# A change to a kernel

A Trainium2 kernel in raw Bass. Each change is traced through the code before it is run; then its result is given, and at the end why.

## The inputs

The reference program's inputs, by name, type and shape:

~~~text
L0_attn_x: float32 [16, 512, 128]
L0_attn_Wq: float32 [128, 128]
L0_attn_Wk: float32 [32, 128]
L0_attn_Wv: float32 [32, 128]
L0_attn_Wo: float32 [128, 128]
L0_attn_q_gain: float32 [16]
L0_attn_pair_mix: float32 [8, 2, 2]
L0_ffn_router_w: float32 [8, 128]
L0_ffn_w_gate: float32 [8, 256, 128]
L0_ffn_w_up: float32 [8, 256, 128]
L0_ffn_w_down: float32 [8, 128, 256]
~~~

## The kernel

This version passes the check below. Parts that the changes do not touch are left out, as marked.

~~~python
from contextlib import ExitStack
import concourse.bass as bass
import numpy as np
from concourse import mybir
F32 = mybir.dt.float32
F32R = mybir.dt.float32r
BF16 = mybir.dt.bfloat16
I32 = mybir.dt.int32
U32 = mybir.dt.uint32
ALU = mybir.AluOpType
ACT = mybir.ActivationFunctionType
AX = mybir.AxisListType
P = 128
SEQS, SEQ = 16, 512
DIM, HEADS, KV, HD = 128, 16, 4, 8
J = HEADS // KV
WIN = 32
CH = P // WIN
TPS = SEQ // P
NT = SEQS * TPS
TOK = SEQS * SEQ
QF, KF = HEADS * HD, KV * HD
RF = QF + KF
PF = 2 * RF + KF
EXP, FF = 8, 256
CAP = TOK + P
SLACK = EXP * (P - 1) // P
NB = 2 * NT + SLACK + 1
JITTER = 2.0 * 0.01
RT_OPS = 17
SPARE = 8
ROWS = EXP * CAP + SPARE * P
CELLS = SEQS * EXP
U = 8
RMS_EPS, LN_EPS = 1e-6, 1e-5
NEG = -1.7e38
assert NB % U == 0 and KF == WIN and QF == P
(L_XHAT, L_PROJ, L_RMS, L_TR, L_KBD, L_SMAX, L_ST, L_PV, L_OUT) = (2, 3, 4, 5, 6, 7, 8, 9, 10)
(L_WO, L_NB2, L_XN2, L_TX2, L_RT, L_RANK, L_SCAT) = (11, 12, 13, 14, 15, 17, 21)
PRO = 24
(B_LOAD, B_BT, B_GU, B_HT, B_DN, B_STORE) = (0, 2, 3, 4, 5, 6)
C_FIRST = 4
class At:
    def __init__(self, i, c):
        self.i, self.c = i, c
    def live(self, n):
        return not isinstance(self.i, int) or 0 <= U * self.i + self.c < n
    @property
    def n(self):
        return self.i * U + self.c
    def mod(self, m):
        return self.c % m
    def per(self, m):
        return self.i * (U // m) + self.c // m
def wait(eng, sem, value):
    if not isinstance(value, int) or value > 0:
        eng.wait_ge(sem, value)
def apart(eng, passed):
    eng.sem_inc(passed, 1)
def run(eng, chain, per, q, at=0):
    count = [at]
    def link(ins):
        count[0] += 1
        ins.then_inc(chain, 1)
        eng.wait_ge(chain, q * per + count[0])
    return link
def steps(eng, total, pro, end, body):
    for s in range(pro):
        body(lambda lag, s=s: At(s // U, s % U - lag))
    with eng.Fori(pro // U, end // U) as i:
        for u in range(U):
            body(lambda lag, u=u: At(i, u - lag))
    for s in range(end, total):
        body(lambda lag, s=s: At(s // U, s % U - lag))
def kernel_body(nc, x, w_proj, rope, gain, wo_self, wo_pair, mix_self, mix_pair, w_router,
                w_gu, w_dn, ident_in, ident16_in, kvmask_in, oneblk_in, smq_in, smk_in, stsel_in,
                stmask_in, tri_in, region_in, cells_in, out):
    xs_dram = nc.dram_tensor("expert_in", (ROWS, DIM), F32, kind="Internal").ap()
    ys_dram = nc.dram_tensor("expert_out", (NB * P, DIM), F32, kind="Internal").ap()
    v_dram = nc.dram_tensor("v_rows", (TOK, KF), F32, kind="Internal").ap()
    x_v = x.rearrange("(t p) d -> p t d", p=P)
    out_v = out.rearrange("(t p) d -> p t d", p=P)
    with ExitStack() as ctx:
        def sb(name, shape, dt=F32):
            return ctx.enter_context(nc.sbuf_tensor(name, shape, dt))
        def sem(name):
            return ctx.enter_context(nc.semaphore(name))
# ... lines 88 to 95 left out
        wdn = sb("wdn", [P, EXP, 2, DIM])
        ident, ident16 = sb("ident", [P, P]), sb("ident16", [P, P], BF16)
        kvmask = sb("kvmask", [P, 2, KV, WIN])
        oneblk = sb("oneblk", [P, KF])
# ... lines 100 to 103 left out
        region = sb("region", [P, EXP])
        cells = sb("cells", [P, 2 * CELLS + 2 + EXP + NB])
        zero = sb("zero", [P, DIM])
        xa = sb("xa", [P, NT, DIM])
        st1, mv1 = sb("st1", [P, TPS, 6]), sb("mv1", [P, 2, TPS, 2])
        ln1, rs1, nb1 = sb("ln1", [P, 2, TPS]), sb("rs1", [P, 2, TPS]), sb("nb1", [P, 2, TPS])
        st2, mv2 = sb("st2", [P, TPS, 6]), sb("mv2", [P, 2, TPS, 2])
        ln2, rs2, nb2 = sb("ln2", [P, 2, TPS]), sb("rs2", [P, 2, TPS]), sb("nb2", [P, 2, TPS])
        xh, xhT = sb("xh", [P, 4, DIM]), sb("xhT", [P, 4, P])
        sq, ss = sb("sq", [P, 4, RF]), sb("ss", [P, 4, RF // HD])
# ... lines 114 to 145 left out
        tabs, tail = sb("tabs", [1, 2 * P], I32), sb("tail", [1, EXP], I32)
        digits, packed = sb("digits", [1, NB // U, U]), sb("packed", [1, NB // U], I32)
        summed = sb("summed", [1, NB // U])
        xb, xbT = sb("xb", [P, 4, DIM]), sb("xbT", [P, 4, P])
        sil, h, hT = sb("sil", [P, 2, FF]), sb("h", [P, 4, FF]), sb("hT", [P, 4, FF])
        yb = sb("yb", [P, 4, DIM])
        ga = sb("ga", [P, 8, 2, DIM])
        acc, oo = sb("acc", [P, 2, DIM]), sb("oo", [P, 4, DIM])
        chb = ctx.enter_context(nc.psum_tensor("chb", [P, CH, 512], F32))
        pp, pv, tp, pm = (ctx.enter_context(nc.psum_tensor(n, [P, 512], F32))
                          for n in ("pp", "pv", "tp", "pm"))
        tp16 = tp[0:2 * CH * KV, P:P + P // 2].bitcast(BF16)
        LG, PREF, TOT = P, P + TPS * EXP, P + 2 * TPS * EXP
        c_attn, c_moe, c_mem, c_tab, c_zero = (sem(n) for n in (
            "const_attn", "const_moe", "const_mem", "const_tab", "const_zero"))
        passed = sem("passed")
        x_in, v_saved, v_in = sem("x_in"), sem("v_saved"), sem("v_in")
        chain, rt_chain, rk_chain, tb_chain = (sem(n) for n in ("dve_chain", "rt_chain", "rk_chain", "tb_chain"))
        rec_ok, mh_ok, acc_ok = sem("rec_ok"), sem("mh_ok"), sem("acc_ok")
        ln1_stats, act_ln, rstd1, nb1_ok = sem("ln1_stats"), sem("act_ln"), sem("rstd1"), sem("nb1_ok")
        ln2_stats, rstd2, nb2_ok = sem("ln2_stats"), sem("rstd2"), sem("nb2_ok")
        xh_ok, tx_done, xhT_ok, proj_done = sem("xh_ok"), sem("tx_done"), sem("xhT_ok"), sem("proj_done")
# ... lines 168 to 172 left out
        ty_done, yT_ok, wo_done, x2_ok = sem("ty_done"), sem("yT_ok"), sem("wo_done"), sem("x2_ok")
# ... lines 174 to 179 left out
        xb_in = [sem(f"xb_in{n}") for n in range(4)]
        yb_out = [sem(f"yb_out{n}") for n in range(4)]
        bt_done, xbT_ok, gu_done, sil_ok, h_ok = (sem(n) for n in ("bt_done", "xbT_ok", "gu_done", "sil_ok", "h_ok"))
# ... lines 183 to 186 left out
        bt_ps, dn_ps = (tp, pm), (pp, pv)
        block = ctx.enter_context(nc.Block())
        @block.sync
        def _(sp):
            def load_x(q):
                sp.dma_start(xa[:, bass.ds(q * TPS, TPS), :],
                             x_v[:, bass.ds(q * TPS, TPS), :]).then_inc(x_in, 16)
# ... lines 194 to 232 left out
            def addr(b):
                return sp.value_load(tabs[0:1, bass.ds(b, 1)], min_val=0, max_val=ROWS - P)
            def load(b):
                at = addr(b.n)
                wait(sp, bt_done, b.n - 3)
                sp.dma_start(xb[:, b.mod(4), :], xs_dram[bass.ds(at, P), :])\
                  .then_inc(xb_in[b.mod(4)], 16)
            def store(b):
                sp.wait_ge(yb_ok, b.n + 1)
                sp.dma_start(ys_dram[bass.ds(b.n * P, P), :], yb[:, b.mod(4), :])\
                  .then_inc(yb_out[b.mod(4)], 16)
            def slot(at, only=None):
                b = at(B_LOAD)
                if b.live(NB):
                    load(b)
                b = at(B_STORE)
                if b.live(NB):
                    store(b)
            def store_out(k, par):
                sp.wait_ge(comb_ok, k + 2)
                apart(sp, passed)
                sp.dma_start(out_v[:, bass.ds(k, 2), :], oo[:, 2 * par:2 * par + 2, :])\
                  .then_inc(stored[par], 16)
            def turn(i, first=None, second=None):
                for u in range(U):
                    slot(lambda lag, u=u: At(i, u - lag))
                    if u == 2 and second is not None:
                        store_out(second * TPS + 2, 1)
                    if u == 6 and first is not None:
                        store_out(first * TPS, 0)
            turn(0)
            with sp.Fori(1, C_FIRST) as i:
                turn(i)
            turn(C_FIRST, 0)
            with sp.Fori(C_FIRST + 1, NB // U) as i:
                turn(i, i - C_FIRST, i - C_FIRST - 1)
            for s in range(NB, NB + B_STORE):
                slot(lambda lag, s=s: At(s // U, s % U - lag))
            in_b = NB // U - C_FIRST
            store_out((in_b - 1) * TPS + 2, 1)
            with sp.Fori(in_b, SEQS) as m:
# ... lines 274 to 278 left out
        def _(act):
            for dst, src in ((ident, ident_in), (wp, w_proj), (tab, rope), (gn, gain), (wos, wo_self),
                             (wop, wo_pair), (mixs, mix_self), (mixp, mix_pair), (wr, w_router),
                             (ident16, ident16_in), (kvmask, kvmask_in), (oneblk, oneblk_in),
# ... lines 283 to 290 left out
            def step(at):
# ... lines 292 to 323 left out
                    if t.mod(4) == 0:
                        wait(act, v_saved, (t.per(4) - 1) * 16)
                    nc.scalar.copy(vtok[:, t.mod(8), :], pp[:, 2 * RF:PF]).then_inc(v_ok, 1)
                t = at(L_XHAT)
                if t.live(NT):
                    v, par = t.mod(4), t.mod(8) // 4
                    act.wait_ge(nb1_ok, t.per(4) + 1)
                    wait(act, tx_done, t.n - 3)
                    nc.scalar.activation(xh[:, v, :], xa[:, t.n, :], ACT.Identity, scale=rs1[:, par, v:v + 1],
                                         bias=nb1[:, par, v:v + 1]).then_inc(xh_ok, 1)
                t = at(L_KBD)
                if t.live(NT):
                    act.wait_ge(kbd_ok, t.n + 1)
                    nc.scalar.copy(kbdr[:, t.mod(4), :, :, :, :], kbd[:, t.mod(4), :, :, :, :]).then_inc(kbdr_ok, 1)
                for half in range(2):
                    t = at(L_XN2 + half)
                    if t.live(NT) and t.mod(4) == 3:
                        par = t.mod(8) // 4
                        act.wait_ge(nb2_ok, t.per(4) + 1)
                        wait(act, scat[par], t.per(8) * 2 * TPS * 16)
                        for v in (2 * half, 2 * half + 1):
                            last = nc.scalar.activation(xn2[:, TPS * par + v, :], xa[:, t.n - 3 + v, :], ACT.Identity,
                                                        scale=rs2[:, par, v:v + 1], bias=nb2[:, par, v:v + 1])
                        last.then_inc(xn2_ok, 1)
                for lag, u, stats, mv, ln, rs, done in ((1, 0, ln1_stats, mv1, ln1, rs1, rstd1),
                                                        (L_NB2, 3, ln2_stats, mv2, ln2, rs2, rstd2)):
                    t = at(lag)
                    if t.live(NT) and t.mod(4) == u:
                        par, q = t.mod(8) // 4, t.per(4)
                        act.wait_ge(stats, 2 * (q + 1))
                        nc.scalar.activation(ln[:, par, :], mv[:, par, :, 1], ACT.Ln, bias=LN_EPS).then_inc(done, 1)
                        act.wait_ge(done, 2 * q + 1)
                        nc.scalar.activation(rs[:, par, :], ln[:, par, :], ACT.Exp, scale=-0.5).then_inc(done, 1)
                t = at(L_ST)
                if t.live(NT):
                    r = t.mod(2)
                    wait(act, pv_done, t.n - 1)
                    for half in range(2):
                        act.wait_ge(st_done, 2 * t.n + half + 1)
                        if t.mod(4) == 0 and half == 0:
                            nc.scalar.activation(pT[:, r, 0, 0:P], chb[:, 0, 0:P], ACT.Exp)
                            last = nc.scalar.activation(pT[:, r, 1, :], chb[:, 1, 0:2 * P], ACT.Exp)
                        else:
                            two = slice(2 * half, 2 * half + 2)
                            last = nc.scalar.activation(pT[:, r, two, :], chb[:, two, 0:2 * P], ACT.Exp)
                        last.then_inc(exp_ok, 1)
                t = at(L_SMAX)
                if t.live(NT):
                    act.wait_ge(tm_done, t.n + 1)
                    wait(act, st_done, 2 * t.n - 2)
                    nc.scalar.copy(stmov[0:2 * CH * KV, t.mod(2), :, :],
                                   tp16.unsqueeze(1).to_broadcast([2 * CH * KV, 2, P])).then_inc(stm_ok, 1)
                t = at(L_OUT)
                if t.live(NT):
                    act.wait_ge(ty_done, t.n + 1)
                    wait(act, wo_done, t.n - 1)
                    nc.scalar.copy(yT[:, t.mod(2), :], tp[:, 2 * P:3 * P]).then_inc(yT_ok, 1)
                t = at(L_RT + 1)
                if t.live(NT) and t.mod(4) == 3:
                    act.wait_ge(dd_ok, t.per(4) + 1)
                    nc.scalar.activation(ee[:, :, :, :], dd[:, :, :, :], ACT.Exp).then_inc(ee_ok, 1)
                t = at(L_TX2)
                if t.live(NT) and t.mod(4) == 3:
                    act.wait_ge(tx2_done, t.per(4) + 1)
                    wait(act, lg_done, t.per(4))
                    nc.scalar.copy(xn2T[:, :, :], tp[:, :].rearrange("p (v n) -> p v n", v=TPS)).then_inc(xn2T_ok, 1)
            act.wait_ge(c_mem, 1)
            steps(act, NT + L_SCAT + 1, PRO, NT, step)
            def slot(at):
                b = at(B_BT)
                if b.live(NB):
                    act.wait_ge(bt_done, b.n + 1)
                    wait(act, gu_done, b.n - 3)
                    nc.scalar.copy(xbT[:, b.mod(4), :], bt_ps[b.mod(2)][:, 0:P]).then_inc(xbT_ok, 1)
                b = at(B_HT)
                if b.live(NB):
                    act.wait_ge(ht_done, b.n + 1)
                    wait(act, dn_done, b.n - 3)
                    nc.scalar.copy(hT[:, b.mod(4), :], chb[:, 2 + b.mod(2), 0:FF]).then_inc(hT_ok, 1)
                b = at(B_GU)
                if b.live(NB):
                    act.wait_ge(gu_done, b.n + 1)
                    wait(act, h_ok, b.n - 1)
                    nc.scalar.activation(sil[:, b.mod(2), :], chb[:, b.mod(2), 0:FF], ACT.Silu).then_inc(sil_ok, 1)
            act.preload_act_table_set("silu_and_others")
            steps(act, NB + B_STORE, U, NB, slot)
        @block.tensor
        def _(pe):
            pe.wait_ge(c_attn, 20 * 16)
            pe.wait_ge(c_mem, 3)
            def step(at):
                t = at(L_SMAX)
                if t.live(NT):
# ... lines 417 to 419 left out
                    for pair in range(2):
                        wait(pe, exp_ok, 2 * t.n - 3 + pair)
                        rows = slice(pair * 2 * WIN, (pair + 1) * 2 * WIN)
                        both_chunks = [(c, P if r == 0 and c == 0 else 2 * P) for c in (2 * pair, 2 * pair + 1)]
                        for c, w in both_chunks:
                            nc.tensor.matmul(chb[:, c, 0:w], smq[:, :], smk[:, 0:w], start=True, stop=False)
                        for c, w in both_chunks:
                            k = kbdr[rows, r, c % 2, :, :, :].rearrange("p a b c -> p (a b c)")
                            last = nc.tensor.matmul(chb[:, c, 0:w], qr[rows, r, :], k[:, 0:w],
                                                    start=False, stop=True)
                        last.then_inc(smax_done, 1)
                t = at(L_PROJ)
                if t.live(NT):
                    pe.wait_ge(xh_ok, t.n + 1)
                    b = at(L_TX2 + 1)
                    if b.live(NT) and b.mod(4) == 3:
                        pe.wait_ge(xn2T_ok, b.per(4) + 1)
                    b = at(L_OUT + 1)
                    if b.live(NT):
                        pe.wait_ge(yT_ok, b.n + 1)
                    b = at(L_SMAX + 1)
                    if b.live(NT):
                        pe.wait_ge(stm_ok, b.n + 1)
                    nc.tensor.transpose(tp[:, 0:P], xh[:, t.mod(4), :], ident[:, :]).then_inc(tx_done, 1)
                t = at(L_RT)
                if t.live(NT) and t.mod(4) == 3:
                    pe.wait_ge(xn2T_ok, t.per(4) + 1)
                    b = at(L_WO + 1)
                    if b.live(NT):
                        pe.wait_ge(x2_ok, b.n + 1)
                    b = at(L_RANK + 2)
                    if b.live(NT):
                        pe.wait_ge(rank_read, b.per(4) + 1)
                    for v in range(TPS):
                        last = nc.tensor.matmul(pm[:, LG + v * EXP:LG + (v + 1) * EXP], xn2T[:, v, :], wr[:, :],
                                                start=True, stop=True)
                    last.then_inc(lg_done, 1)
                t = at(L_WO)
                if t.live(NT):
                    pe.wait_ge(yT_ok, t.n + 1)
                    b = at(L_RANK + 1)
                    if b.live(NT) and b.mod(4) == 3:
                        pe.wait_ge(rank_read, b.per(4) + 1)
                    b = at(L_RT)
                    if b.live(NT) and b.mod(4) == 3:
                        pe.wait_ge(lg_read, b.per(4) + 1)
                    nc.tensor.matmul(pm[:, 0:DIM], yT[:, t.mod(2), :], wo[:, :], start=True, stop=True)\
                      .then_inc(wo_done, 1)
                t = at(L_PROJ)
                if t.live(NT):
                    pe.wait_ge(xhT_ok, t.n + 1)
                    wait(pe, t12_ok, t.n)
                    nc.tensor.matmul(pp[:, 0:PF], xhT[:, t.mod(4), :], wp[:, :], start=True, stop=True)\
                      .then_inc(proj_done, 1)
                t = at(L_ST)
                if t.live(NT):
# ... lines 476 to 479 left out
                    for pair in range(2):
# ... lines 481 to 485 left out
                        rows = slice(pair * 2 * WIN, (pair + 1) * 2 * WIN)
                        both_chunks = [(c, 1 if r == 0 and c == 0 else 2) for c in (2 * pair, 2 * pair + 1)]
                        for c, halves in both_chunks:
                            nc.tensor.matmul(chb[:, c, 0:halves * P], stsel[:, c, :], mov[:, 0:halves * P],
                                             start=True, stop=False)
                        for c, halves in both_chunks:
                            for half in range(halves):
                                last = nc.tensor.matmul(chb[:, c, half * P:(half + 1) * P], k[rows, c % 2, half, :],
                                                        qk[rows, r, 0:QF], start=False, stop=(half == halves - 1))
                        last.then_inc(st_done, 1)
                t = at(L_RANK)
                if t.live(NT) and t.mod(4) == 3:
                    pe.wait_ge(both_ok, t.per(4) + 1)
                    b = at(L_WO)
                    pe.wait_ge(x2_ok, b.n + 1 if b.live(NT) else NT)
                    pref = pm[:, PREF:PREF + TPS * EXP].rearrange("p (v e) -> p v e", v=TPS)
                    m = both[:, t.mod(8) // 4, :, :]
                    nc.tensor.matmul(pm[:, PREF:PREF + TPS * EXP], tri[:, 0, :], m.rearrange("p v e -> p (v e)"),
                                     start=True, stop=False, skip_group_check=True)
                    for v in range(TPS - 1):
                        n = TPS - 1 - v
                        nc.tensor.matmul(pref[:, v + 1:TPS, :], tri[:, 1, :],
                                         m[:, v, :].unsqueeze(1).to_broadcast([P, n, EXP]),
                                         start=False, stop=(v == TPS - 2), skip_group_check=True)
                    for v in range(TPS):
                        last = nc.tensor.matmul(pm[:, TOT:TOT + EXP], tri[:, 1, :], m[:, v, :], start=False,
                                                stop=(v == TPS - 1), skip_group_check=True)
                    last.then_inc(rank_done, 1)
                t = at(L_SMAX)
                if t.live(NT):
# ... lines 516 to 519 left out
                    else:
                        b = at(L_OUT + 1)
                        if b.live(NT):
                            pe.wait_ge(yT_ok, b.n + 1)
                    nc.tensor.transpose(tp16, mm[:, t.mod(2), :, :].rearrange("p a b -> p (a b)"), ident16[:, :])\
                      .then_inc(tm_done, 1)
                t = at(L_PV)
                if t.live(NT):
# ... lines 528 to 531 left out
                    for what in range(2):
                        for half in range(2):
                            for c in range(CH):
                                first = t.mod(4) == 0 and c == 0
                                if half == 1 and first:
                                    continue
                                if what == 1:
# ... lines 539 to 541 left out
                                else:
                                    lhs = vext[:, r, c - 1, :] if c else vext[:, r - 1, CH - 1, :]
                                last = nc.tensor.matmul(pv[c * WIN:(c + 1) * WIN, what * P:(what + 1) * P], lhs,
                                                        pT[:, t.mod(2), c, half * P:(half + 1) * P],
                                                        start=(half == 0), stop=(half == 1 or first),
# ... lines 547 to 549 left out
                if t.live(NT):
# ... lines 551 to 555 left out
                    if b.live(NT):
                        pe.wait_ge(yT_ok, b.n + 1)
                    nc.tensor.transpose(tp[:, 2 * P:3 * P], y[:, t.mod(2), :], ident[:, :]).then_inc(ty_done, 1)
                t = at(L_TX2)
                if t.live(NT) and t.mod(4) == 3:
                    par = t.mod(8) // 4
                    pe.wait_ge(xn2_ok, 2 * (t.per(4) + 1))
# ... lines 563 to 568 left out
                    for v in range(TPS):
                        last = nc.tensor.transpose(tp[:, v * P:(v + 1) * P], xn2[:, TPS * par + v, :], ident[:, :])
                    last.then_inc(tx2_done, 1)
            steps(pe, NT + L_SCAT + 1, PRO, NT, step)
            pe.wait_ge(cols_ok, 1)
            for n in range(4):
                last = nc.tensor.transpose(pm[0:1, n * P:(n + 1) * P], cols[:, n:n + 1], ident[:, :])
            last.then_inc(colsT_done, 1)
            pe.wait_ge(tabs_ok, 1)
            pe.wait_ge(c_moe, 32)
            def experts(i):
                return pe.value_load(packed[0:1, bass.ds(i, 1)], min_val=0, max_val=EXP ** U - 1)
            def slot(at, expert, load=None):
                b = at(B_GU)
                if b.live(NB):
                    e = expert(b)
                    pe.wait_ge(xbT_ok, b.n + 1)
                    wait(pe, h_ok, b.n - 1)
                    nc.tensor.matmul(chb[:, b.mod(2), :], xbT[:, b.mod(4), :], wgu[:, e, :],
                                     start=True, stop=True).then_inc(gu_done, 1)
                if load:
                    load()
                b = at(B_HT)
                if b.live(NB):
                    pe.wait_ge(h_ok, b.n + 1)
                    wait(pe, hT_ok, b.n - 1)
                    for k in range(2):
                        last = nc.tensor.transpose(chb[:, 2 + b.mod(2), k * P:(k + 1) * P],
                                                   h[:, b.mod(4), k * P:(k + 1) * P], ident[:, :])
                    last.then_inc(ht_done, 1)
                b = at(B_DN)
                if b.live(NB):
                    e = expert(b)
                    pe.wait_ge(hT_ok, b.n + 1)
                    wait(pe, yb_ok, b.n - 1)
                    for k in range(2):
                        last = nc.tensor.matmul(dn_ps[b.mod(2)][:, 0:DIM], hT[:, b.mod(4), k * P:(k + 1) * P],
                                                wdn[:, e, k, :], start=(k == 0), stop=(k == 1))
                    last.then_inc(dn_done, 1)
                b = at(B_BT)
                if b.live(NB):
                    pe.wait_ge(xb_in[b.mod(4)], (b.per(4) + 1) * 16)
                    wait(pe, xbT_ok, b.n - 1)
                    nc.tensor.transpose(bt_ps[b.mod(2)][:, 0:P], xb[:, b.mod(4), :], ident[:, :]).then_inc(bt_done, 1)
            def turn(i, first, second, upto=U):
                words = {}
                if first:
                    words[-1] = experts(i - 1)
                def expert(b):
                    return words[b.c // U] // EXP ** b.mod(U) % EXP
                def load():
                    words[0] = experts(i)
                for u in range(upto):
                    slot(lambda lag, u=u: At(i, u - lag), expert, load if second and u == 1 else None)
            turn(0, False, True)
            with pe.Fori(1, NB // U) as i:
                turn(i, True, True)
            turn(NB // U, True, False, B_STORE)
        @block.vector
        def _(dve):
            nc.vector.memset(qk[:, :, :], 0.0).then_inc(chain, 1)
            nc.vector.memset(zero[:, :], 0.0).then_inc(chain, 1)
            dve.wait_ge(chain, 2)
            nc.vector.memset(vext[:, :, :, :], 0.0).then_inc(c_mem, 1)
            dve.wait_ge(c_attn, 20 * 16)
            for u in range(TPS):
                for n in range(2):
                    nc.vector.tensor_tensor(tab[:, u, n, 0:QF], tab[:, u, n, 0:QF], gn[:, :], ALU.mult)
# ... lines 637 to 639 left out
            nc.vector.scalar_tensor_tensor(out=wo[:, :], in0=wos[:, :], scalar=mixs[:, 0:1], in1=wor[:, :],
                                           op0=ALU.mult, op1=ALU.add).then_inc(c_mem, 1)
            def stats(st, mv, t0, par, done, q):
                for v in range(TPS):
                    last = nc.vector.bn_stats(st[:, v, :], xa[:, t0 + v, :])
                last.then_inc(done, 1)
                dve.wait_ge(done, 2 * q + 1)
                apart(dve, passed)
                for v in range(TPS):
                    last = nc.vector.bn_aggr(mv[:, par, v, :], st[:, v, :])
                last.then_inc(done, 1)
            first_slot = cells[:, 0:CELLS]
            step_expert = cells[:, CELLS:2 * CELLS]
# ... lines 653 to 655 left out
            def over_experts(a):
                return a.unsqueeze(2).to_broadcast([P, TPS, EXP])
            def one_hot(link, k, par):
                link(nc.vector.scalar_tensor_tensor(
                    out=iw[:, :, :], in0=dd[:, k, :, :], scalar=0.0,
                    in1=order.unsqueeze(1).to_broadcast([P, TPS, EXP]), op0=ALU.is_ge, op1=ALU.mult))
                link(nc.vector.tensor_reduce(mi[:, :], iw[:, :, :], AX.X, ALU.max))
                link(nc.vector.tensor_tensor(oh[:, par, k, :, :], iw[:, :, :], over_experts(mi[:, :]), ALU.is_equal))
            def choose(t):
                q, par = t.per(4), t.mod(8) // 4
                link = run(dve, rt_chain, RT_OPS, q)
                dve.wait_ge(lg_read, q + 1)
                link(nc.vector.scalar_tensor_tensor(out=ab[:, :, :], in0=lg[:, :, :], scalar=-1.0,
                                                    in1=lg[:, :, :], op0=ALU.mult, op1=ALU.max))
                link(nc.vector.tensor_reduce(m12[:, 0, :], lg[:, :, :], AX.X, ALU.max))
                link(nc.vector.tensor_tensor(dd[:, 0, :, :], lg[:, :, :], over_experts(m12[:, 0, :]), ALU.subtract))
                one_hot(link, 0, par)
                link(nc.vector.scalar_tensor_tensor(out=ms[:, :, :], in0=oh[:, par, 0, :, :], scalar=NEG,
                                                    in1=lg[:, :, :], op0=ALU.mult, op1=ALU.add))
                link(nc.vector.tensor_reduce(m12[:, 1, :], ms[:, :, :], AX.X, ALU.max))
                wait(dve, ee_ok, q)
                nc.vector.tensor_tensor(dd[:, 1, :, :], ms[:, :, :], over_experts(m12[:, 1, :]), ALU.subtract)\
                  .then_inc(dd_ok, 1)
                dve.wait_ge(dd_ok, q + 1)
            def choose_more(t):
                q, par = t.per(4), t.mod(8) // 4
                link = run(dve, rt_chain, RT_OPS, q, 8)
                one_hot(link, 1, par)
                wait(dve, rank_done, q - 1)
                nc.vector.tensor_tensor(both[:, par, :, :], oh[:, par, 0, :, :], oh[:, par, 1, :, :], ALU.add)\
                  .then_inc(both_ok, 1)
                for k in range(2):
                    link(nc.vector.tensor_tensor(ff[:, k, :, :], ab[:, :, :], over_experts(m12[:, k, :]), ALU.max))
                link(nc.vector.scalar_tensor_tensor(out=ff[:, :, :, :], in0=ff[:, :, :, :], scalar=JITTER,
                                                    in1=dd[:, :, :, :], op0=ALU.mult, op1=ALU.add))
            def weigh(t):
                q, par = t.per(4), t.mod(8) // 4
                link = run(dve, rt_chain, RT_OPS, q, RT_OPS - 3)
                dve.wait_ge(ee_ok, q + 1)
                link(nc.vector.scalar_tensor_tensor(out=keep[:, :, :, :], in0=ff[:, :, :, :], scalar=0.0,
                                                    in1=ee[:, :, :, :], op0=ALU.is_ge, op1=ALU.mult))
                link(nc.vector.tensor_reduce(sums[:, :, :], keep[:, :, :, :], AX.X, ALU.add))
                link(nc.vector.reciprocal(w12[:, bass.ds(t.n - 3, TPS), :].rearrange("p v k -> p k v"), sums[:, :, :]))
            def slots(t):
                q, par = t.per(4), t.mod(8) // 4
                link = run(dve, rk_chain, 3, q)
                dve.wait_ge(rank_done, q + 1)
                nc.vector.tensor_tensor(base[:, q + 1, :], base[:, q, :], pm[:, TOT:TOT + EXP], ALU.add)
                nc.vector.tensor_tensor(rk[:, :, :], pm[:, PREF:PREF + TPS * EXP].rearrange("p (v e) -> p v e", v=TPS),
                                        base[:, q, :].unsqueeze(1).to_broadcast([P, TPS, EXP]), ALU.add)\
                  .then_inc(rank_read, 1)
                dve.wait_ge(rank_read, q + 1)
                link(nc.vector.tensor_tensor(prod[:, :, :, :], oh[:, par, :, :, :],
                                             rk[:, :, :].unsqueeze(1).to_broadcast([P, 2, TPS, EXP]), ALU.mult))
                link(nc.vector.tensor_reduce(slotf[:, :, :], prod[:, :, :, :], AX.X, ALU.add))
                link(nc.vector.tensor_copy(slot_all[:, q, :].rearrange("p (v k) -> p k v", k=2), slotf[:, :, :]))
                wait(dve, scat[par], t.per(8) * 2 * TPS * 16)
                nc.vector.tensor_copy(slot_r[:, par, :, :], slotf[:, :, :]).then_inc(slot_ok, 1)
            def step(at):
                t = at(L_RT)
                if t.live(NT) and t.mod(4) == 3:
                    dve.wait_ge(lg_done, t.per(4) + 1)
                    wait(dve, rt_chain, t.per(4) * RT_OPS)
# ... lines 719 to 721 left out
                if t.live(NT):
                    r = t.mod(2)
                    def chunk_max(c0, c1, halves):
                        src = chb[:, c0:c1, 0:halves * P].rearrange("p c (h g k) -> p c g h k", h=halves, g=KV)
                        dst = mx[:, r, c0 * KV:c1 * KV].rearrange("p (c g) -> p c g", g=KV)
                        return nc.vector.tensor_reduce(dst, src, AX.XY, ALU.max)
                    dve.wait_ge(smax_done, 2 * t.n + 1)
                    if t.mod(4) == 0:
                        chunk_max(0, 1, 1)
                        chunk_max(1, 2, 2).then_inc(max_ok, 1)
                    else:
                        chunk_max(0, 2, 2).then_inc(max_ok, 1)
                    dve.wait_ge(smax_done, 2 * t.n + 2)
                    chunk_max(2, 4, 2).then_inc(max_ok, 1)
                    dve.wait_ge(max_ok, 2 * t.n + 2)
                    wait(dve, tm_done, t.n - 1)
                    nc.vector.tensor_scalar(mm[:, r, 0, :], mx[:, r, :], -1.0, None, ALU.mult).then_inc(mh_ok, 1)
                    dve.wait_ge(mh_ok, t.n + 1)
                    nc.vector.scalar_tensor_tensor(out=mm[:, r, 1, :], in0=mx[:, r, :], scalar=-1.0,
                                                   in1=mm[:, r, 0, :], op0=ALU.mult, op1=ALU.subtract)\
                      .then_inc(mm_ok, 1)
                t = at(L_WO)
                if t.live(NT):
                    dve.wait_ge(wo_done, t.n + 1)
                    nc.vector.tensor_tensor(xa[:, t.n, :], xa[:, t.n, :], pm[:, 0:DIM], ALU.add).then_inc(x2_ok, 1)
                    if t.mod(4) == 3:
                        dve.wait_ge(x2_ok, t.n + 1)
                        apart(dve, passed)
                        stats(st2, mv2, t.n - 3, t.mod(8) // 4, ln2_stats, t.per(4))
                t = at(L_OUT)
                if t.live(NT):
                    dve.wait_ge(pv_done, t.n + 1)
                    nc.vector.transpose(nd[:, :], pv[:, 0:2 * P]).then_inc(nd_ok, 1)
                    dve.wait_ge(nd_ok, t.n + 1)
                    nc.vector.reciprocal(rec[:, :], nd[:, P:2 * P].rearrange("p (h d) -> p h d", d=HD)[:, :, 0])\
                      .then_inc(rec_ok, 1)
                    dve.wait_ge(rec_ok, t.n + 1)
                    wait(dve, ty_done, t.n - 1)
                    nc.vector.tensor_tensor(y[:, t.mod(2), :].rearrange("p (h d) -> p h d", d=HD),
                                            nd[:, 0:P].rearrange("p (h d) -> p h d", d=HD),
                                            rec[:, :].unsqueeze(2).to_broadcast([P, HEADS, HD]), ALU.mult)\
                      .then_inc(y_ok, 1)
                t = at(L_RT)
                if t.live(NT) and t.mod(4) == 3:
                    choose(t)
                t = at(L_RT + 1)
                if t.live(NT) and t.mod(4) == 3:
                    choose_more(t)
                t = at(L_RANK)
                if t.live(NT) and t.mod(4) == 3:
                    weigh(t)
                    slots(t)
                t = at(L_TR)
                if t.live(NT):
                    dve.wait_ge(t4_ok, t.n + 1)
                    wait(dve, st_done, 2 * t.n - 6)
                    wait(dve, kprev_ok, t.n - 2)
                    nc.vector.transpose(qk[:, t.mod(4), 0:RF], t4[:, t.mod(4), :]).then_inc(tr_ok, 1)
                t = at(L_PROJ)
                if t.live(NT):
                    r = t.mod(4)
                    dve.wait_ge(v_ok, t.n + 1)
                    wait(dve, t3_ok, t.n - 3)
                    nc.vector.tensor_tensor(t1[:, r, :], pp[:, 0:RF], tab[:, r, 0, :], ALU.mult)
                    nc.vector.tensor_tensor(t2[:, r, :], pp[:, RF:2 * RF], tab[:, r, 1, :], ALU.mult)\
                      .then_inc(t12_ok, 1)
                    dve.wait_ge(sq_ok, t.n + 1)
                    wait(dve, rms_ok, t.n - 3)
                    nc.vector.tensor_reduce(ss[:, r, :], sq[:, r, :].rearrange("p (h d) -> p h d", d=HD),
                                            AX.X, ALU.add).then_inc(ss_ok, 1)
                t = at(0)
                if t.live(NT) and t.mod(4) == 0:
                    dve.wait_ge(x_in, (t.per(4) + 1) * 16)
                    stats(st1, mv1, t.n, t.mod(8) // 4, ln1_stats, t.per(4))
                for lag, u, mv, rs, nb, ready, done in ((1, 0, mv1, rs1, nb1, rstd1, nb1_ok),
                                                        (L_NB2, 3, mv2, rs2, nb2, rstd2, nb2_ok)):
                    t = at(lag)
                    if t.live(NT) and t.mod(4) == u:
                        par = t.mod(8) // 4
                        dve.wait_ge(ready, 2 * (t.per(4) + 1))
                        nc.vector.scalar_tensor_tensor(out=nb[:, par, :], in0=mv[:, par, :, 0], scalar=-1.0,
                                                       in1=rs[:, par, :], op0=ALU.mult, op1=ALU.mult).then_inc(done, 1)
            steps(dve, NT + L_SCAT + 1, PRO, NT, step)
            link = run(dve, tb_chain, 0, 0)
            nc.vector.tensor_copy(tail[0:1, :], base[0:1, SEQS, :]).then_inc(tail_ok, 1)
            link(nc.vector.tensor_tensor(cnt[:, :], base[:, 1:, :].rearrange("p g e -> p (g e)"), first_slot,
                                         ALU.subtract))
            link(nc.vector.tensor_scalar(cnt_i[:, :], cnt[:, :], float(P - 1), None, ALU.add))
            link(nc.vector.tensor_scalar(cnt_i[:, :], cnt_i[:, :], P.bit_length() - 1, None, ALU.arith_shift_right))
            link(nc.vector.tensor_copy(cb[:, :], cnt_i[:, :]))
            nc.vector.memset(start[:, 0:EXP], 0.0)
            link(nc.vector.tensor_copy(start[:, EXP:CELLS], cb[:, 0:CELLS - EXP]))
            link(nc.vector.tensor_tensor(nblk[:, :], cb[:, :], start[:, :], ALU.subtract))
            def running(a, to, unit, op):
                shift, turn = unit, 0
                while shift < CELLS:
                    b = to[turn % 2]
                    nc.vector.tensor_copy(b[:, 0:shift], a[:, 0:shift])
                    link(nc.vector.tensor_tensor(b[:, shift:CELLS], a[:, shift:CELLS], a[:, 0:CELLS - shift], op))
                    a, shift, turn = b, 2 * shift, turn + 1
                return a
            ends = running(nblk, cum, 1, ALU.add)
            link(nc.vector.tensor_tensor(cnt[:, :], cb[:, :], ends[:, :], ALU.subtract))
            nc.vector.tensor_scalar(off[:, CELLS:CELLS + 1], ends[:, CELLS - 1:CELLS], -float(P), float(EXP * CAP),
                                    ALU.mult, ALU.add)
            link(nc.vector.scalar_tensor_tensor(out=off[:, 0:CELLS], in0=cnt[:, :], scalar=float(P), in1=first_slot,
                                                op0=ALU.mult, op1=ALU.add))
# ... lines 829 to 845 left out
            nc.vector.tensor_copy(tabs[0:1, :], pm[0:1, 0:2 * P])
            link(nc.vector.tensor_tensor(digits[0:1, :, :].rearrange("p i u -> p (i u)"), pm[0:1, 2 * P:2 * P + NB],
                                         powers, ALU.mult))
            link(nc.vector.tensor_reduce(summed[0:1, :], digits[0:1, :, :], AX.X, ALU.add))
# ... lines 850 to 862 left out
            def slot(at):
                b = at(B_GU)
                if b.live(NB):
                    dve.wait_ge(sil_ok, b.n + 1)
                    wait(dve, ht_done, b.n - 3)
                    nc.vector.tensor_tensor(h[:, b.mod(4), :], sil[:, b.mod(2), :], chb[:, b.mod(2), FF:2 * FF],
                                            ALU.mult).then_inc(h_ok, 1)
                b = at(B_DN)
                if b.live(NB):
                    dve.wait_ge(dn_done, b.n + 1)
                    wait(dve, yb_out[b.mod(4)], b.per(4) * 16)
                    nc.vector.tensor_copy(yb[:, b.mod(4), :], dn_ps[b.mod(2)][:, 0:DIM]).then_inc(yb_ok, 1)
            def combine(m, r):
                k = m * 8 + r
                dve.wait_ge(gath[r], (m + 1) * 32)
                wait(dve, comb_ok, k - 1)
                nc.vector.scalar_tensor_tensor(out=acc[:, r % 2, :], in0=ga[:, r, 0, :], scalar=w12[:, k, 0:1],
                                               in1=xa[:, k, :], op0=ALU.mult, op1=ALU.add).then_inc(acc_ok, 1)
                dve.wait_ge(acc_ok, k + 1)
                wait(dve, stored[r % 4 // 2], (m * 2 + r // 4) * 16)
                nc.vector.scalar_tensor_tensor(out=oo[:, r % 4, :], in0=ga[:, r, 1, :], scalar=w12[:, k, 1:2],
                                               in1=acc[:, r % 2, :], op0=ALU.mult, op1=ALU.add).then_inc(comb_ok, 1)
            def turn(i, m=None, half=0):
                for u in range(U):
                    slot(lambda lag, u=u: At(i, u - lag))
                    if m is not None and u % 2:
                        combine(m, half * TPS + u // 2)
            turn(0)
# ... lines 891 to 893 left out
            turn(C_FIRST + 1, 0, 1)
            in_b = (NB // U - C_FIRST) // 2
            with dve.Fori(1, in_b) as m:
                for half in range(2):
                    turn(m * 2 + C_FIRST + half, m, half)
            turn(NB // U - 1, in_b, 0)
            for s in range(NB, NB + B_STORE):
                slot(lambda lag, s=s: At(s // U, s % U - lag))
            for r in range(TPS, 2 * TPS):
                combine(in_b, r)
# ... lines 904 to 990 left out
def _constants():
# ... lines 992 to 997 left out
    rope = np.stack([np.concatenate([np.tile(m, (1, HEADS)), np.tile(m, (1, KV)) * HD ** 0.5], 1)
# ... lines 999 to 1002 left out
    spread = parity[:, :, None] * np.tile(kv, (CH, 1))[:, None, :]
# ... lines 1004 to 1006 left out
    smq[:WIN] = np.tile(np.eye(WIN), (1, J))
    smk[:WIN] = np.concatenate([np.tile(cur, (1, KV)), np.tile(old, (1, KV))], 1)
# ... lines 1009 to 1012 left out
    stsel[2 * CH * KV:2 * CH * KV + WIN] = np.tile(np.eye(WIN)[:, None, None, :], (1, CH, KV, 1))
    stmask = np.zeros((P - 2 * CH * KV, 2, P))
    stmask[:WIN] = np.stack([np.tile(cur.T, (1, J)), np.tile(old.T, (1, J))], 1)
    cell_e = np.tile(np.arange(EXP), SEQS)
# ... lines 1017 to 1033 left out
def kernel(**inputs):
# ... lines 1035 to 1040 left out
    for name, a in given.items():
        a = np.ascontiguousarray(a)
        arrays[name] = a
        args[name] = nc.dram_tensor(name, a.shape, mybir.dt.from_np(a.dtype), kind="ExternalInput").ap()
    out = nc.dram_tensor("out", (TOK, DIM), F32, kind="ExternalOutput").ap()
# ... lines 1046 to 1049 left out
~~~

## The check

Each version is built for the chip and then run in the instruction-level simulator with its race detector on. The run must end, and the outputs must be finite and agree with the reference within bounds. A version can fail by a data race, a semaphore race, a deadlock, NaN or inf, wrong values, a read of memory that it has not written, or a refusal by the build. The simulator fills memory that was never written with NaN and refuses most reads of bytes that still belong to an earlier tile.

## Change 1, to the kernel above

~~~diff
--- before.py
+++ after.py
@@ -36,7 +36,7 @@
 NEG = -1.7e38
 assert NB % U == 0 and KF == WIN and QF == P
 (L_XHAT, L_PROJ, L_RMS, L_TR, L_KBD, L_SMAX, L_ST, L_PV, L_OUT) = (2, 3, 4, 5, 6, 7, 8, 9, 10)
-(L_WO, L_NB2, L_XN2, L_TX2, L_RT, L_RANK, L_SCAT) = (11, 12, 13, 14, 15, 17, 21)
+(L_WO, L_NB2, L_XN2, L_TX2, L_RT, L_RANK, L_SCAT) = (11, 12, 13, 14, 15, 16, 20)
 PRO = 24
 (B_LOAD, B_BT, B_GU, B_HT, B_DN, B_STORE) = (0, 2, 3, 4, 5, 6)
 C_FIRST = 4
@@ -345,12 +345,13 @@
                             last = nc.scalar.activation(xn2[:, TPS * par + v, :], xa[:, t.n - 3 + v, :], ACT.Identity,
                                                         scale=rs2[:, par, v:v + 1], bias=nb2[:, par, v:v + 1])
                         last.then_inc(xn2_ok, 1)
-                for lag, u, stats, mv, ln, rs, done in ((1, 0, ln1_stats, mv1, ln1, rs1, rstd1),
-                                                        (L_NB2, 3, ln2_stats, mv2, ln2, rs2, rstd2)):
+                for lag, u, stats, per, mv, ln, rs, done in (
+                        (1, 0, ln1_stats, 2, mv1, ln1, rs1, rstd1),
+                        (L_NB2, 3, ln2_stats, TPS + 1, mv2, ln2, rs2, rstd2)):
                     t = at(lag)
                     if t.live(NT) and t.mod(4) == u:
                         par, q = t.mod(8) // 4, t.per(4)
-                        act.wait_ge(stats, 2 * (q + 1))
+                        act.wait_ge(stats, per * (q + 1))
                         nc.scalar.activation(ln[:, par, :], mv[:, par, :, 1], ACT.Ln, bias=LN_EPS).then_inc(done, 1)
                         act.wait_ge(done, 2 * q + 1)
                         nc.scalar.activation(rs[:, par, :], ln[:, par, :], ACT.Exp, scale=-0.5).then_inc(done, 1)
@@ -447,7 +448,7 @@
                     b = at(L_WO + 1)
                     if b.live(NT):
                         pe.wait_ge(x2_ok, b.n + 1)
-                    b = at(L_RANK + 2)
+                    b = at(L_RANK + 3)
                     if b.live(NT):
                         pe.wait_ge(rank_read, b.per(4) + 1)
                     for v in range(TPS):
@@ -596,6 +597,11 @@
                         last = nc.tensor.transpose(chb[:, 2 + b.mod(2), k * P:(k + 1) * P],
                                                    h[:, b.mod(4), k * P:(k + 1) * P], ident[:, :])
                     last.then_inc(ht_done, 1)
+                b = at(B_BT)
+                if b.live(NB):
+                    pe.wait_ge(xb_in[b.mod(4)], (b.per(4) + 1) * 16)
+                    wait(pe, xbT_ok, b.n - 1)
+                    nc.tensor.transpose(bt_ps[b.mod(2)][:, 0:P], xb[:, b.mod(4), :], ident[:, :]).then_inc(bt_done, 1)
                 b = at(B_DN)
                 if b.live(NB):
                     e = expert(b)
@@ -605,11 +611,6 @@
                         last = nc.tensor.matmul(dn_ps[b.mod(2)][:, 0:DIM], hT[:, b.mod(4), k * P:(k + 1) * P],
                                                 wdn[:, e, k, :], start=(k == 0), stop=(k == 1))
                     last.then_inc(dn_done, 1)
-                b = at(B_BT)
-                if b.live(NB):
-                    pe.wait_ge(xb_in[b.mod(4)], (b.per(4) + 1) * 16)
-                    wait(pe, xbT_ok, b.n - 1)
-                    nc.tensor.transpose(bt_ps[b.mod(2)][:, 0:P], xb[:, b.mod(4), :], ident[:, :]).then_inc(bt_done, 1)
             def turn(i, first, second, upto=U):
                 words = {}
                 if first:
@@ -744,10 +745,6 @@
                 if t.live(NT):
                     dve.wait_ge(wo_done, t.n + 1)
                     nc.vector.tensor_tensor(xa[:, t.n, :], xa[:, t.n, :], pm[:, 0:DIM], ALU.add).then_inc(x2_ok, 1)
-                    if t.mod(4) == 3:
-                        dve.wait_ge(x2_ok, t.n + 1)
-                        apart(dve, passed)
-                        stats(st2, mv2, t.n - 3, t.mod(8) // 4, ln2_stats, t.per(4))
                 t = at(L_OUT)
                 if t.live(NT):
                     dve.wait_ge(pv_done, t.n + 1)
@@ -761,16 +758,6 @@
                                             nd[:, 0:P].rearrange("p (h d) -> p h d", d=HD),
                                             rec[:, :].unsqueeze(2).to_broadcast([P, HEADS, HD]), ALU.mult)\
                       .then_inc(y_ok, 1)
-                t = at(L_RT)
-                if t.live(NT) and t.mod(4) == 3:
-                    choose(t)
-                t = at(L_RT + 1)
-                if t.live(NT) and t.mod(4) == 3:
-                    choose_more(t)
-                t = at(L_RANK)
-                if t.live(NT) and t.mod(4) == 3:
-                    weigh(t)
-                    slots(t)
                 t = at(L_TR)
                 if t.live(NT):
                     dve.wait_ge(t4_ok, t.n + 1)
@@ -801,6 +788,31 @@
                         dve.wait_ge(ready, 2 * (t.per(4) + 1))
                         nc.vector.scalar_tensor_tensor(out=nb[:, par, :], in0=mv[:, par, :, 0], scalar=-1.0,
                                                        in1=rs[:, par, :], op0=ALU.mult, op1=ALU.mult).then_inc(done, 1)
+                t = at(L_WO)
+                if t.live(NT):
+                    q, v = t.per(4), t.mod(4)
+                    wait(dve, ln2_stats, q * (TPS + 1))
+                    dve.wait_ge(x2_ok, t.n + 1)
+                    apart(dve, passed)
+                    nc.vector.bn_stats(st2[:, v, :], xa[:, t.n, :]).then_inc(ln2_stats, 1)
+                    if v == 3:
+                        dve.wait_ge(ln2_stats, (TPS + 1) * q + TPS)
+                        apart(dve, passed)
+                        for n in range(TPS):
+                            last = nc.vector.bn_aggr(mv2[:, t.mod(8) // 4, n, :], st2[:, n, :])
+                        last.then_inc(ln2_stats, 1)
+                t = at(L_RT)
+                if t.live(NT) and t.mod(4) == 3:
+                    choose(t)
+                t = at(L_RT + 1)
+                if t.live(NT) and t.mod(4) == 3:
+                    choose_more(t)
+                t = at(L_RANK)
+                if t.live(NT) and t.mod(4) == 3:
+                    slots(t)
+                t = at(L_RT + 2)
+                if t.live(NT) and t.mod(4) == 3:
+                    weigh(t)
             steps(dve, NT + L_SCAT + 1, PRO, NT, step)
             link = run(dve, tb_chain, 0, 0)
             nc.vector.tensor_copy(tail[0:1, :], base[0:1, SEQS, :]).then_inc(tail_ok, 1)
~~~

### Trace

1. Hunks in order.
 - Constants: `L_RANK` 17→16, `L_SCAT` 21→20. Every `steps(..., NT + L_SCAT + 1, ...)` now has 85 trips.
 - ACT: the layer-norm loop gains `per`, which is 2 for `ln1_stats` and 5 for `ln2_stats`.
 - PE: the `L_RT` guard on `rank_read` goes from `L_RANK + 2` to `L_RANK + 3`, which touches `pm`.
 - PE experts: the `B_BT` transpose moves before `B_DN`. It touches `tp`/`pm`, `xb`, `bt_done`.
 - DVE: the four-tile `stats(st2, ...)` and the choose/rank blocks leave their places.
 - DVE: at the end of the step, one `bn_stats` per tile, then `choose`, `choose_more`, `slots`, and `weigh` at `L_RT + 2`. Touches `st2`, `mv2`, `ln2_stats`, `x2_ok`, `rt_chain`, `rk_chain`, `pm`.

2. Phases. A group's last tile has n ≡ 3 mod 4. With s the step, `L_RT` = 15 falls at s ≡ 2, `L_RANK` = 16 and `L_RT + 1` = 16 both at s ≡ 3, `L_RT + 2` = 17 at s ≡ 0. For tile 3 these are steps 18, 19, 19, 20; for tile 63 they are 78, 79, 79, 80. The last step is 84, so everything runs. `PRO` = 24 exceeds the largest lag printed, 20, so `live` returning True in the loop (steps 24 to 63) is truthful.

3. Could PE's RANK and DVE deadlock, now that both sit in one step? In step 19, PE waits `both_ok` ≥ 1 and `x2_ok` ≥ 9 (tile 8). DVE reaches `both_ok` only after its SMAX, WO, OUT, TR, PROJ and NB2 work of step 19.
 - SMAX needs `smax_done` for tile 12, issued first in PE's step. Its `tm_done` ≥ 11 means tile 10, from step 17.
 - WO needs `wo_done` for tile 8, before RANK in PE's order.
 - OUT needs `pv_done` for tile 9, from PE step 18 (`L_PV` = 9).
 - PROJ needs `v_ok` and `sq_ok` for tile 16; the projection matmul precedes RANK.
 - NB2 (s ≡ 3) needs `rstd2` for tile 7. ACT does that before its exp, `tm_done` and `ty_done` waits, from statistics of DVE step 18.
 None of these needs a PE instruction after RANK. After `both_ok`, `slots` waits `rank_done`, which PE then delivers. No cycle closes among the printed lines.

4. `t4_ok` comes from a part left out, as do the scatter lines. What is checkable is the offset: `slots` to scatter remains 4 lags, 17/21 against 16/20. The first tile of a group scatters one step after its `slots`, step 20 for tile 0.

5. Is `rt_chain` still numbered right? `choose` links 3 + 3 + 2 = 8, `choose_more` starts at 8 and links 3 + 2 + 1 to 14, and `weigh` starts at 14 and links 3 to 17 = `RT_OPS`. The order is steps 18, 19, 20, then `choose` of the next group at 22. At step 22 `wait(dve, rt_chain, t.per(4) * RT_OPS)` asks 17, reached at step 20. `slots` uses `rk_chain` and lies between them without touching this count. This closes.

6. May `ee` be overwritten before the delayed `weigh` reads it, or `dd` before ACT's exp reads it? `weigh` of group 0 waits `ee_ok` ≥ 1 at step 20; ACT supplies it at step 19 (`L_RT + 1`). The next `dd[:, 0]` write is at step 22, after `weigh` has seen the exp finished. The next `ee` write needs `dd_ok` ≥ 2, issued after `weigh`'s links were waited for. `ff`, `ab` and `m12` follow the same order. `w12` is read only by `combine`, after step 84.

7. Who else is in bank `pm` while RANK uses it? At step 18 the LG matmuls run, then WO waits `lg_read` ≥ 1. At step 19 WO for tile 8 runs before RANK; RANK waits `x2_ok` ≥ 9, so its reader is done, and `both_ok` follows `lg_read`. At step 20 the WO guard `at(L_RANK + 1)` has n = 3, so `rank_read` ≥ 1 is waited for. At step 22 the RT guard `at(L_RANK + 3)` is again lag 19: n = 3, `rank_read` ≥ 1. With the old + 2 it would be n = 4 and per(4) + 1 = 2, so the + 3 is the matching value.

8. The tail of that bank: step 75 ranks tile 59 with `x2_ok` ≥ NT because WO is dead; tile 63's WO was at step 74. RT at 78 waits `rank_read` ≥ 15, given by tile 59's `slots` at 75. RANK at 79 waits `both_ok` ≥ 16. Within RANK, the first matmul's `start=True` clears the bank's bits, and TOT with `start=False` then overwrites and adds, as the Trainium skill's PSUM page describes. LG and WO results are already consumed. This closes.

9. Statistics. Tile 0, step 11: wait `ln2_stats` ≥ 0 is skipped; `x2_ok` ≥ 1 is waited for, so `xa` is written; `bn_stats` raises it to 1. Tiles 1 to 3 give 2, 3, 4. At tile 3 the wait is 5·0 + 4 = 4, then four `bn_aggr` and 5. ACT waits 5·1. Group 1 starts with wait 5, which orders its `st2` write after the previous aggregation reads. Group 15: starts at 75, waits 79, ends 80; ACT waits 80.

10. Can another increment meet those waits? All `ln2_stats` increments come from the DVE queue, which the Trainium skill calls strict FIFO; the value 5q + 4 needs all four `bn_stats`. ACT's threshold needs the final `bn_aggr`. No second incrementer is printed.

11. `mv2` slots: group 2 aggregates in step 22 into par 0. Group 0's `nb2` ran at step 15 after waiting `rstd2` ≥ 2, so ACT's Ln had read `mv2`, and DVE's own read completed before `nb2_ok` and long before. At step 15 NB2 needs group 0's statistics, which DVE issued at step 14, so putting them at the end of the step makes no cycle. ACT's `xn2` reads follow `nb2_ok`.

12. Slot buffers: `slots` waits `scat[par]` for the group two earlier. That group's last tile scatters at n + 20 and the new `slots` is at n + 8 + 16 = n + 24. The ACT `xn2` write (from n + 8 + 13) also keeps its `scat` wait. `both[par]` is guarded by `rank_done` ≥ q − 1. `base[q+1]` precedes the waited `rank_read` on the same queue.

13. Expert reorder. In PE slot s: GU(s−3), HT(s−4), BT(s−2), DN(s−5). BT waits `xb_in` from SP slot s−2 and `xbT_ok` ≥ s−3, from ACT slot s−2. SP's preceding store in slot s−3 concerns block s−9, whose DN was in PE slot s−4. BT therefore needs nothing from DN of slot s, and DN's `hT_ok` for s−5 comes from ACT slot s−1. ACT's slot begins with `bt_done`, now reached sooner. Banks are disjoint, `bt_ps` = (tp, pm) and `dn_ps` = (pp, pv). In slots 2 to 4 DN is not live, so the handover of `tp`/`pm` from the first phase is unaltered. In the last turn BT is not live. `load()` still precedes HT, and `words` are unaffected.

14. Legality: `st2[:, v, :]` and `mv2[:, par, n, :]` have the shapes the helper used; the local names `per`, `q`, `v` collide with nothing printed. `slots` still takes one PSUM input per instruction.

15. Weighing: no fault was found. The riskiest access is RANK's write to `pm` one step earlier, closed by `pe.wait_ge(both_ok, ...)` with the `x2_ok` wait, and by the `rank_read` guards whose lags match. The residual doubt is the part left out around the GPSIMD queue. The forecast is a pass.

Verdict before the run: it passes the check (chance of passing: 88 in 100).

### Result

The version passed the check.

## Why change 1 passed

A near version deadlocked:

~~~text
DeadlockException: Deadlock detected!
simulate(): machine quiescent with 24 timeline(s) still parked — deadlock:
  Core 0: PE waits for DVE, DVE waits for PE.
  The program has branches, so an instruction said to be still to come may never run.
  Core 0: PE is stuck at I-3558 (Matmult, kernel.py:455): rank_read (Sem162) is 0 and must be >= 1. DVE I-6428 (TensorTensor, kernel.py:705) would add 1, but comes 65 instructions after I-6318, where DVE is stuck; 7 more instructions would add to it.
[cut]
~~~

From that version to this one:

~~~diff
--- before.py
+++ after.py
@@ -449,5 +449,5 @@
                     if b.live(NT):
                         pe.wait_ge(x2_ok, b.n + 1)
-                    b = at(L_RANK + 2)
+                    b = at(L_RANK + 3)
                     if b.live(NT):
                         pe.wait_ge(rank_read, b.per(4) + 1)
~~~

The place most easily broken is the guard before the LG matmuls. `L_RT` works at steps 18, 22, 26 and so on, and PE must not write `pm` there until the previous group's `slots` has read PREF and TOT. `slots` now runs at steps 19, 23 and so on.

With `b = at(L_RANK + 3)`, lag 19, step 18 gives n = -1. That is not live, so the first group waits for no `rank_read`. Step 22 gives n = 3 and asks `rank_read` ≥ 1, supplied at step 19. The old code had the same lag as 17 + 2.

The near version's `L_RANK + 2` is lag 18. At step 18 tile 0 is live and PE asks `rank_read` ≥ 1, but the first increment needs the group's own logits. The message shows this: PE at a Matmult with `rank_read` at 0, and DVE's increment 65 instructions past the point where DVE is stuck. DVE's own wait is not named; likely it is `lg_done`, which PE has not yet raised.

The deciding rule comes from the code: the guard must name the previous group, whose read is issued three steps earlier, not the group being started. The simulator pass proves nothing about the chip.

The trace in hindsight. The forecast was right. Step 7 decided it: lag 19 is kept, and + 2 would ask 2 at step 22. It did not run the guard at step 18, where + 2 already asks 1 of a count still 0; that is where the near version stopped.

Step 13 has one false clause: "In the last turn BT is not live". `turn(NB // U, True, False, B_STORE)` covers slots NB to NB + 5, and `B_BT` is 2, so blocks NB - 2 and NB - 1 are transposed there. The step's argument on waits still covers them.

Step 4 rested on left-out lines for `t4_ok` and the scatter. The pass settles, for the simulator, the doubt about the GPSIMD queue.

To carry over. When a stage's lag constant moves, recompute each guard written as that constant plus an offset, and run it on the first live trip as well as a later one: it must name an earlier read, not one that depends on the waiting instruction.
